# A change to a kernel

A Trainium2 kernel in raw Bass. Each change is traced through the code before it is run; then its result is given, and at the end why.

## The inputs

The reference program's inputs, by name, type and shape:

~~~text
x: float32 [8, 256, 288]
cond_1152: float32 [8, 288]
L0_cond_w_qkv: float32 [288, 864]
L0_cond_b_qkv: float32 [864]
L0_cond_w_proj: float32 [288, 288]
L0_cond_b_proj: float32 [288]
L0_cond_w_fc1: float32 [288, 1152]
L0_cond_b_fc1: float32 [1152]
L0_cond_w_fc2: float32 [1152, 288]
L0_cond_b_fc2: float32 [288]
L0_cond_w_ada: float32 [288, 1728]
L0_cond_b_ada: float32 [1728]
L1_cond_P: float32 [288, 64]
L1_cond_W: float32 [2016, 288]
L1_cond_b: float32 [2016]
~~~

## The kernel

This version passes the check below. Parts that the changes do not touch are left out, as marked.

~~~python
from contextlib import ExitStack
import numpy as np
import concourse.bass as bass
from concourse import mybir
B, N, D = 8, 256, 288
H = 16
HD = D // H
HID = 4 * D
R = 64
P128 = 128
KB, KP = 3, 96
NT = N // P128
FT = HID // P128
HG, GH = 4, 4
# ... lines 15 to 17 left out
PER_SAMPLE_SQ = 3
SQUARINGS = (B - 1) * PER_SAMPLE_SQ
QR_STEPS = R // B
LN_EPS = 1e-6
KIND = {"shift_a": 0, "scale_a": 1, "gate_a": 2, "shift_f": 3, "scale_f": 4, "gate_f": 5}
MOD = ["shift_a", "scale_a", "shift_f", "scale_f"]
WCHUNK = 4
CHUNKS = R // WCHUNK
Q4 = B // 2
def at_least(engine, semaphore, value):
    if isinstance(value, int) and value <= 0:
        return
    engine.wait_ge(semaphore, value)
# ... lines 31 to 33 left out
def build(nc, t):
# ... lines 35 to 37 left out
    with ctx:
        def sb(name, shape, dt=f32, where=ctx):
            return where.enter_context(nc.sbuf_tensor(name, shape, dt))
        def sem(name):
            return ctx.enter_context(nc.semaphore(name))
        ident = sb("ident", [P128, P128])
        sel = sb("sel", [P128, P128])
        wqkv_hi, wqkv_lo = sb("wqkv_hi", [KP, KB, 3 * D], f32r), sb("wqkv_lo", [KP, KB, 3 * D], f32r)
        wfc1_hi, wfc1_lo = sb("wfc1_hi", [KP, KB, HID], f32r), sb("wfc1_lo", [KP, KB, HID], f32r)
        wfc2_hi, wfc2_lo = sb("wfc2_hi", [P128, FT, D], f32r), sb("wfc2_lo", [P128, FT, D], f32r)
        wproj = sb("wproj", [P128, HG, D])
        bqk = sb("bqk", [P128, 6])
        bv = sb("bv", [P128, D])
        bfc1 = sb("bfc1", [P128, FT])
        bfc2 = sb("bfc2", [P128, D])
        mod = sb("mod", [KP, len(MOD) * KB, B])
# ... lines 54 to 60 stand in the diff
        striu = sb("striu", [R, R])
# ... lines 62 to 67 stand in the diff
            .rearrange("p (q k) -> p q k", q=Q4)
        rowmask = sb("rowmask", [KP, KB, R + 1])
        Pm = sb("Pm", [KP, KB, R + 1])
# ... lines 71 to 75 left out
        gates = sb("gates", [B, 2 * D])
        wada = sb("wada", [KP, KB, 6 * D], f32, setup_ctx)
        raw_qkv = sb("raw_qkv", [KP, KB, 3 * D], f32, setup_ctx)
        raw_fc1 = sb("raw_fc1", [KP, KB, HID], f32, setup_ctx)
        raw_fc2 = sb("raw_fc2", [P128, FT, D], f32, setup_ctx)
# ... lines 81 to 85 left out
        o_nrm = sb("o_nrm", [P128, HG, N])
        skew_ctx = ExitStack()
        wskew = sb("wskew", [KP, 3, KB, WCHUNK, R], f32, skew_ctx)
# ... lines 89 to 92 left out
        xa = sb("xa", [P128, NT, D])
        xb = sb("xb", [P128, NT, D])
# ... lines 95 to 98 left out
        h32 = sb("h32", [KP, KB, N])
        h1_hi, h1_lo = sb("h1_hi", [KP, KB, N], f32r), sb("h1_lo", [KP, KB, N], f32r)
        h2_hi, h2_lo = sb("h2_hi", [KP, KB, N], f32r), sb("h2_lo", [KP, KB, N], f32r)
# ... lines 102 to 108 stand in the diff
        gb2 = sb("gb2", [P128, D])
        gated = sb("gated", [P128, 2, D])
        rot_out = probs[0:R, 0:3, :, :, :].rearrange("p a b c n -> p (a b c n)")[:, 0:B * D]\
# ... lines 112 to 118 left out
        x3T = (h32[:], g32[0:KP])
        z_sb = (gated[0:R, 0, 0:N], gated[0:R, 1, 0:N])
        x_fin = (xa, xb)
# ... lines 122 to 141 stand in the diff
        def _(sp):
# ... lines 143 to 174 stand in the diff
            sp.wait_ge(S["gates_stored"], 16)
            load(gate_bc[:], gate_dram[0, :].partition_broadcast(P128), S["gate_in"])
            sp.wait_ge(S["ones_set"], 1)
            sp.wait_ge(S["setup_done"], 1)
# ... lines 179 to 195 left out
            def next_xa(n):
                sp.wait_ge(S["xn1"], n * NT)
                sp.dma_start(xa[:], t["x"][n]).then_inc(S["xa_in"], 16)
            def x3_to_scratch(n):
                sp.wait_ge(S["x3_out"], (n + 1) * NT)
                sp.dma_start(x3_dram[n], xb[:]).then_inc(S["x3_stored"], 16)
            def next_xb(n):
                sp.dma_start(gate_bc[:], gate_dram[bass.ds(n, 1), :].rearrange("o d -> (o d)")
                             .partition_broadcast(P128)).then_inc(S["gate_in"], 16)
                sp.wait_ge(S["x3_stored"], n * 16)
# ... lines 206 to 213 stand in the diff
                if not last_attention:
                    next_xa(i + 2)
                negmax(i + 1)
                x3_to_scratch(i)
                next_xb(i + 1)
# ... lines 219 to 240 left out
        def _(pe):
            def mm(out, lhsT, rhs, start, stop):
                return pe.matmul(out, lhsT, rhs, start=start, stop=stop)
            def mm3(out, lhsT, rhs, start, stop):
# ... lines 245 to 264 stand in the diff
                for f in range(2):
                    last = mm(out(slice(f * R, (f + 1) * R)), lhsT(slice(f * R, (f + 1) * R)),
                              rhs(slice(f * R, (f + 1) * R)), True, True)
# ... lines 268 to 281 stand in the diff
                                  lambda p: rhs[p, q, :])
                return last
            def turned(bk, src):
                for q in range(Q4):
                    last = halves(lambda p: bank[p, bk, q * R:(q + 1) * R], lambda p: src[p, q, :],
                                  lambda p: ident[p, p])
# ... lines 288 to 294 stand in the diff
                    if k == 1:
                        last = halves(lambda p: bank[p, 0, 0:Q4 * R], lambda p: ones[p, :],
                                      lambda p: X[p].rearrange("p b j -> p (b j)"))
                    elif k < EXP_ROUNDS - 1:
# ... lines 299 to 301 left out
                last.then_inc(S["exp_pe"], 1)
            def square(s):
                by_register(pe, S["exp_out"], s + EXP_ROUNDS, S["passed_pe"])
                per_sample(6, 0, XT, X)
                per_sample(6, Q4 * R, X, XT).then_inc(S["exp_pe"], 1)
            def qr(n, k, bk, o):
                pe.wait_ge(S["pivot_out"], n * QR_STEPS + (k + 1))
                for kb in range(KB):
                    mm(bank[0:KP, bk, o:o + R], pivot[:, kb:kb + 1].to_broadcast([KP, KP]), Pm[:, kb, 0:R],
                       kb == 0, kb == KB - 1)
                mm(bank[0:KP, bk, o + R:o + 2 * R], pivot[:, KB:KB + 1].to_broadcast([KP, KP]), Pm[:, 0, 0:R],
                   True, True).then_inc(S["dots_pe"], 1)
# ... lines 314 to 351 left out
            def qk(n, i):
# ... lines 353 to 363 left out
            def v(n):
                for tt in range(NT):
                    for kb in range(KB):
                        last = mm3(bank[:, tt, 0:D], (h1_hi[:, kb, tt * P128:(tt + 1) * P128],
                                                      h1_lo[:, kb, tt * P128:(tt + 1) * P128]),
                                   (wqkv_hi[:, kb, 2 * D:3 * D], wqkv_lo[:, kb, 2 * D:3 * D]), kb == 0, kb == KB - 1)
                    last.then_inc(S["v_pe"], 1)
            def max_scores(n, h):
# ... lines 372 to 381 left out
            def max_transpose(n):
                pe.wait_ge(S["max_out"], (n + 1) * H)
                pe.wait_ge(S["sr_out"], n * QR_STEPS + 5)
                for tt in range(NT):
                    last = pe.transpose(bank[0:H, 7, tt * P128:(tt + 1) * P128], rowmax[:, tt, :], ident[:])
                last.then_inc(S["maxt_pe"], 1)
            def scores(n, i):
                if i == 0:
                    pe.wait_ge(S["nm_in"], (n + 1) * 32)
                    pe.wait_ge(S["ones_in"], 16)
                if i >= 2:
                    pe.wait_ge(S["prob_out"], n * 8 + i - 1)
# ... lines 394 to 397 left out
                last.then_inc(S["st_pe"], 1)
            def pv(n, g):
                pe.wait_ge(S["prob_out"], n * 8 + 2 * g + 2)
# ... lines 401 to 408 stand in the diff
                        last = mm(bank[32 * j:32 * j + 32, 6 + g % 2, 0:N], v_aug[:, tt, h, :],
# ... lines 410 to 417 stand in the diff
                    for g in range(HG):
                        last = mm(bank[:, tt, 0:D], o_nrm[:, g, tt * P128:(tt + 1) * P128], wproj[:, g, :],
                                  g == 0, g == HG - 1)
                    last.then_inc(S["proj_pe"], 1)
# ... lines 422 to 424 left out
            def fc1(n, j):
                if j == 0:
                    pe.wait_ge(S["h2_out"], (n + 1) * KB)
                if j >= 2:
                    pe.wait_ge(S["gelu_out"], n * FT + j - 1)
# ... lines 430 to 434 left out
            def fc2(n, k):
                pe.wait_ge(S["glo_out"], n * FT + k + 1)
                for tt in range(NT):
                    last = mm3(bank[:, tt, 0:D], (g_hi[:, k % NG, tt * P128:(tt + 1) * P128],
# ... lines 439 to 549 stand in the diff
            pe.wait_ge(S["x2_out"], (n + 1) * NT)
            for j in range(1, FT):
                fc1(n, j)
# ... lines 553 to 579 left out
        def _(act):
            def split(raw, hi, arrived, done):
                act.wait_ge(S[arrived], 16)
                act.activation(hi[:], raw[:], ACT.Copy).then_inc(S[done], 1)
            def h1(n):
                for kb in range(KB):
                    act.wait_ge(S["h32_1"], n * KB + (kb + 1))
                    act.activation(h1_hi[:, kb, :], h32[:, kb, :], ACT.Copy).then_inc(S["hhi1"], 1)
            def qk(n):
# ... lines 589 to 594 left out
            def h2(n):
                for kb in range(KB):
                    act.wait_ge(S["h32_2"], n * KB + kb + 1)
                    act.activation(h2_hi[:, kb, :], h32[:, kb, :], ACT.Copy).then_inc(S["hhi2"], 1)
# ... lines 599 to 604 left out
            def o_copy(n, g):
                act.wait_ge(S["pv_pe"], n * HG + g + 1)
                at_least(act, S["nrm_out"], n * HG + g - 1 if g >= 1 else n * HG)
                act.activation(o_raw[:, g % 2, :], bank[:, 6 + g % 2, 0:N], ACT.Copy).then_inc(S["o_out"], 1)
            def attention(n, last_attention):
                for i in range(4):
                    exp(n, i)
                o_copy(n, 0)
                exp(n, 4)
                exp(n, 5)
# ... lines 615 to 623 stand in the diff
                    act.wait_ge(S["fc1_pe"], n * FT + j + 1)
                    if j >= NG:
                        act.wait_ge(S["fc2k_pe"], n * FT + j - 2)
                    act.activation(g32[:, j % NG, :], bank[:, 2 + j % 2, 0:N], ACT.Gelu_apprx_tanh,
                                   bias=bfc1[:, j:j + 1]).then_inc(S["gelu_out"], 1)
                    act.wait_ge(S["gelu_out"], n * FT + j + 1)
                    act.activation(g_hi[:, j % NG, :], g32[:, j % NG, :], ACT.Copy).then_inc(S["ghi_out"], 1)
            def step(i, last_attention):
                qk(i + 1)
                h2(i)
                gelu(i)
                attention(i + 1, last_attention)
            act.wait_ge(S["cond_in"], 16)
# ... lines 637 to 646 stand in the diff
            step(B - 2, True)
            h2(B - 1)
            gelu(B - 1)
            with act.Fori(0, B // 2) as i:
                for u in range(2):
                    act.wait_ge(S["t3_pe"], i * 2 + (u + 1))
                    act.activation(x3T[u][:, 2, :], bank[0:KP, 2 * u + 1, 0:N], ACT.Copy).then_inc(S["x3t_rest"], 1)
                for u in range(2):
                    act.wait_ge(S["z_pe"], i * 2 + (u + 1))
                    act.activation(z_sb[u], bank[0:R, 2 * u + 1, N:2 * N], ACT.Copy).then_inc(S["z_out"], 1)
        @block.gpsimd
        def _(pool):
            def rstd_of(w, n, mv_sem, eps_sem, out_sem):
                by_register(pool, mv_sem, (n + 1) * NT, S["passed_pool"])
# ... lines 661 to 664 left out
            def root(n, k):
                pool.wait_ge(S["sr_out"], n * QR_STEPS + (k + 1))
                pool.tensor_tensor(small[:, 0:1], sr[:, bass.ds(n * QR_STEPS + k, 1)], power[0:KP, 1:2],
                                   ALU.pow).then_inc(S["root_out"], 1)
            def x2_bias(n):
                pool.wait_ge(S["gate_in"], (n + 1) * 16)
                pool.tensor_tensor(gb2[:], gate_bc[:, D:2 * D], bfc2[:], ALU.mult).then_inc(S["gb2_out"], 1)
                pool.wait_ge(S["gb2_out"], n + 1)
                pool.wait_ge(S["xn2"], (n + 1) * NT)
                pool.tensor_tensor(xb[:], xb[:], gb2[:].unsqueeze(1).to_broadcast([P128, NT, D]),
                                   ALU.add).then_inc(S["x2b_out"], 1)
            def g_low(n, j):
# ... lines 677 to 706 stand in the diff
            pool.memset(power[:, 0:1], -0.5)
            pool.memset(power[:, 1:2], 0.5).then_inc(S["pool_set"], 1)
            pool.wait_ge(S["pool_set"], 1)
# ... lines 710 to 721 left out
        def _(dve):
            links = [0]
            def link(ins):
                links[0] += 1
                ins.then_inc(S["link"], 1)
                dve.wait_ge(S["link"], links[0])
            def split_low(raw, hi, lo, done, out):
                dve.wait_ge(S[done], 1)
                dve.tensor_tensor(lo[:], raw[:], hi[:].bitcast(f32), ALU.subtract).then_inc(S[out], 1)
# ... lines 731 to 742 stand in the diff
                    link(dve.tensor_tensor(As[:], XT[:], matrices(0), ALU.subtract))
                    last = dve.scalar_tensor_tensor(X[:], As[:], -1.0, As[:], ALU.mult, ALU.max)
                elif k == 1:
# ... lines 746 to 761 left out
            def square(s):
# ... lines 763 to 778 left out
            QR_1, QR_7 = bank[0:KP, 1, 384:384 + 2 * R], bank[0:KP, 7, 0:2 * R]
            def qr_first(n, k, where):
                dve.wait_ge(S["dots_pe"], n * QR_STEPS + (k + 1))
                dve.tensor_copy(sr[:], where).then_inc(S["sr_out"], 1)
                dve.wait_ge(S["sr_out"], n * QR_STEPS + (k + 1))
                qlink(n, k, 1, dve.tensor_scalar(hs, sr[:, bass.ds(n * QR_STEPS + (k + R), 1)], 0.0, 0.5, ALU.is_ge,
                                                 ALU.subtract))
            def qr_second(n, k):
# ... lines 787 to 843 left out
                    by_register(dve, stat_sem, n * NT + tt + 1, S["passed"])
                    dve.bn_aggr(mv[:, w, tt, :], stats[:, tt, :]).then_inc(mv_sem, 1)
            def norm_apply(n, w, x, rstd_sem, out_sem):
                dve.wait_ge(rstd_sem, n + 1)
                for tt in range(NT):
                    dve.tensor_scalar(xn[:, tt, :], x[:, tt, :], mv[:, w, tt, 0:1], rstd[:, w, tt:tt + 1],
                                      ALU.subtract, ALU.mult).then_inc(out_sem, 1)
# ... lines 851 to 855 left out
            def h1(n):
                dve.wait_ge(S["t1_pe"], n + 1)
                for kb in range(KB):
                    h32_of(n, kb, 0, 0, S["h32_1"])
            def h1_low(n):
                for kb in range(KB):
                    dve.wait_ge(S["hhi1"], n * KB + kb + 1)
                    dve.tensor_tensor(h1_lo[:, kb, :], h32[:, kb, :], h1_hi[:, kb, :].bitcast(f32),
                                      ALU.subtract).then_inc(S["h1_out"], 1)
            def h2(n):
# ... lines 866 to 871 stand in the diff
                                      ALU.subtract).then_inc(S["h2_out"], 1)
            def qk_low(n, i):
                nh = HEADS[i // 2]
                dve.wait_ge(S["qk_hi_out"], n * 6 + i + 1)
                dve.scalar_tensor_tensor(qk_lo[0:nh * HD, i, :], bank[0:nh * HD, 2 + i % 4, 0:N],
                                         bqk[0:nh * HD, i:i + 1], qk_hi[0:nh * HD, i, :].bitcast(f32),
                                         ALU.add, ALU.subtract).then_inc(S["qk_lo_out"], 1)
            def v_out(n):
                for tt in range(NT):
                    dve.wait_ge(S["v_pe"], n * NT + tt + 1)
                    dve.tensor_tensor(v_aug[:, tt, :, 0:HD], bank[:, tt, 0:D].rearrange("p (h d) -> p h d", d=HD),
                                      bv[:].rearrange("p (h d) -> p h d", d=HD), ALU.add).then_inc(S["v_out"], 1)
            def row_max(n, h):
                dve.wait_ge(S["max_pe"], n * H + h + 1)
                dve.tensor_reduce(rowmax[:, :, h], bank[:, 4 + h % 2, :].rearrange("p (t m) -> p t m", t=NT),
                                  AX.X, ALU.max).then_inc(S["max_out"], 1)
            def neg_max(n):
                dve.wait_ge(S["maxt_pe"], n + 1)
                at_least(dve, S["nm_in"], n * 32)
                dve.tensor_scalar(nm_hi[:], bank[0:H, 7, 0:N], -1.0, None, ALU.mult).then_inc(S["nmhi_out"], 1)
                dve.wait_ge(S["nmhi_out"], n + 1)
# ... lines 893 to 900 stand in the diff
                for tt in range(NT):
                    dve.wait_ge(S["proj_pe"], n * NT + tt + 1)
                    dve.tensor_tensor(gated[:, tt, :], bank[:, tt, 0:D], gate_bc[:, 0:D], ALU.mult).then_inc(S["gated1"], 1)
                for tt in range(NT):
                    dve.wait_ge(S["gated1"], n * NT + tt + 1)
                    dve.tensor_tensor(xb[:, tt, :], xb[:, tt, :], gated[:, tt, :], ALU.add).then_inc(S["x2_out"], 1)
            def x3(n):
                dve.wait_ge(S["fc2k_pe"], (n + 1) * FT)
                dve.wait_ge(S["x2b_out"], n + 1)
                for tt in range(NT):
                    dve.tensor_tensor(gated[:, tt, :], bank[:, tt, 0:D], gate_bc[:, D:2 * D], ALU.mult).then_inc(S["gated2"], 1)
# ... lines 912 to 1019 stand in the diff
                    dve.wait_ge(S["t3_pe"], i * 2 + (u + 1))
                    dve.tensor_copy(x3T[u][:, 0:2, :].rearrange("p a n -> p (a n)"),
                                    bank[0:KP, 2 * u, :]).then_inc(S["x3t_out"], 1)
                for u in range(2):
                    for tt in range(NT):
                        dve.wait_ge(S["rot_pe"], i * 4 + (2 * u + tt + 1))
                        dve.tensor_tensor(x_fin[u][:, tt, :], x_fin[u][:, tt, :], bank[:, 4 + 2 * u + tt, 0:D],
                                          ALU.add).then_inc(S["y_out"], 1)
def layouts(a):
# ... lines 1029 to 1041 left out
    for qk in range(2):
# ... lines 1043 to 1048 left out
    b_qk = np.zeros((P128, 6), f)
# ... lines 1050 to 1055 left out
    w_proj = np.zeros((HG, GH, 32, D), f)
    w_proj[:, :, :HD] = np.asarray(a["L0_cond_w_proj"]).reshape(HG, GH, HD, D)
    w_proj[0, 0, HD] = np.asarray(a["L0_cond_b_proj"])
# ... lines 1059 to 1064 left out
    iu, ju = np.triu_indices(R, k=1)
    w = np.zeros((D, R, R), f)
    w[:, ju, iu] = np.asarray(a["L1_cond_W"]).T
# ... lines 1068 to 1074 stand in the diff
        sel[m // 32 * 32 + HD, m] = 1
    o["sel"] = sel
    o["striu"] = np.triu(np.ones((R, R), f), 1)
    o["eye2"] = np.concatenate([np.eye(R, dtype=f), np.eye(R, dtype=f)])
    o["rowmask"] = blocks(np.tril(np.ones((D, R + 1), f)))
    o["thr"] = np.tile((2.0 ** np.arange(SQUARINGS)).astype(f), (P128, 1))
# ... lines 1081 to 1092 left out
~~~

## The check

Each version is built for the chip and then run in the instruction-level simulator with its race detector on. The run must end, and the outputs must be finite and agree with the reference within bounds. A version can fail by a data race, a semaphore race, a deadlock, NaN or inf, wrong values, a read of memory that it has not written, or a refusal by the build. The simulator fills memory that was never written with NaN and refuses most reads of bytes that still belong to an earlier tile.

## Change 1, to the kernel above

~~~diff
--- before.py
+++ after.py
@@ -54,7 +54,7 @@
         scond = sb("scond", [KP, KB, B])
         ones_r = sb("ones_r", [2, N], f32r)
         power = sb("power", [P128, 2])
-        bskew = sb("bskew", [P128, R])
+        bskew = sb("bskew", [P128, R // 2])
         thr = sb("thr", [P128, SQUARINGS])
         ones = sb("ones", [P128, R])
         eye2 = sb("eye2", [P128, R])
@@ -62,6 +62,7 @@
         bada = sb("bada", [KP, len(MOD) * KB])
         As, X, XT = (sb(n, [P128, Q4, R]) for n in ("As", "X", "XT"))
         keep = sb("keep", [P128, Q4, R], i32)
+        X_flat = X[:].rearrange("p q j -> p (q j)")
         norm1, scl = sb("norm1", [P128, Q4]), sb("scl", [P128, Q4])
         fi = sb("fi", [P128, SQUARINGS, Q4], i32)
         flags = keep[:].bitcast(f32).rearrange("p q r -> p (q r)")[:, 0:Q4 * SQUARINGS]\
@@ -102,7 +103,7 @@
         NS = 6
         qk_hi, qk_lo = sb("qk_hi", [6 * HD, NS, N], f32r), sb("qk_lo", [6 * HD, NS, N], f32r)
         o_raw = sb("o_raw", [P128, 2, N])
-        o_inv = sb("o_inv", [P128, 2, N])
+        o_inv = sb("o_inv", [P128, 2, NT, GH])
         rowmax = sb("rowmax", [P128, NT, H])
         nm_hi, nm_lo = sb("nm_hi", [H, N], f32r), sb("nm_lo", [H, N], f32r)
         gate_bc = sb("gate_bc", [P128, 2 * D])
@@ -122,20 +123,20 @@
         bank = ctx.enter_context(nc.psum_tensor("bank", [P128, 8, 512], f32))
         gate_dram = nc.dram_tensor("gate_scratch", (B, 2 * D), f32).ap()
         x3_dram = nc.dram_tensor("x3_scratch", (B, P128, NT, D), f32).ap()
-        names = """consts wada_in cond_in bias_in p_in qkv_in fc1_in fc2_in
-        silu ada_pe gates_pe ada_out gates_out gates_stored hi_qkv hi_fc1 hi_fc2 lo_qkv split_out ones_set ones_in pool_set
-        link setup_done skew_pe skew_out exp_pe exp_out exp_small keep_out passed passed_pe passed_pool
+        names = """consts ident_in wada_in wada_rest cond_in bias_in p_in qkv_in fc1_in fc2_in
+        silu ada_pe gates_pe ada_out gates_out gates_stored hi_qkv hi_fc1 hi_fc2 lo_qkv split_out adab_pe adab_out ones_set ones_in pool_set
+        link setup_done skew_pe skew_sum perm_pe skew_out exp_pe exp_out exp_small keep_out passed passed_pe passed_pool
         pivot_out dots_pe sr_out root_out qr_link refl_out fac_pe fac_out
         xa_in xb_in x3_stored gate_in
         stat1 stat2 mv1 mv2 eps1 eps2 rstd1 rstd2 xn1 xn2 t1_pe t2_pe h32_1 h32_2 hhi1 hhi2 h1_out h2_out
         qk_pe qk_hi_out qk_lo_out v_pe v_out max_pe max_out maxt_pe nmhi_out nm_out nm_in
-        st_pe prob_out pv_pe o_out bc_pe inv_out nrm_out proj_pe gated1 x2_out
+        st_pe prob_out pv_pe o_out sums_pe inv_out bc_pe nrm_out proj_pe gated1 x2_out
         gb2_out x2b_out fc1_pe gelu_out ghi_out glo_out fc2k_pe gated2 x3_out
         fin_in0 fin_in1 t3_pe x3t_out x3t_rest z_pe z_out rot_pe y_out y_stored"""
         S = {n: sem(n) for n in names.split()}
         stack_in = [sem(f"stack_in{i}") for i in range(6)]
         wskew_in = [sem(f"wskew_in{i}") for i in range(3)]
-        N_CONSTS = 8
+        N_CONSTS = 7
         EXP_ROUNDS = TAYLOR + 2
         block = ctx.enter_context(nc.Block())
         @block.sync
@@ -143,32 +144,35 @@
             def load(dst, src, s):
                 sp.dma_start(dst, src).then_inc(s, 16)
             load(scond[:], t["condT"], S["cond_in"])
-            load(wada[:], t["w_ada"], S["wada_in"])
+            load(wada[:, :, 0:2 * D], t["w_ada"][:, :, 0:2 * D], S["wada_in"])
             load(bada[:], t["b_ada"], S["wada_in"])
-            load(gates[:], t["b_gate"], S["wada_in"])
             load(xa[:], t["x"][0], S["xa_in"])
-            load(ident[:], t["ident"], S["consts"])
+            load(ident[:], t["ident"], S["ident_in"])
             load(raw_qkv[:], t["w_qkv"], S["qkv_in"])
-            load(sel[:], t["sel"], S["consts"])
+            load(wada[:, :, 2 * D:6 * D], t["w_ada"][:, :, 2 * D:6 * D], S["wada_rest"])
+            load(gates[:], t["b_gate"], S["wada_rest"])
+            load(raw_fc1[:], t["w_fc1"], S["fc1_in"])
+            load(bqk[:], t["b_qk"], S["bias_in"])
+            load(raw_fc2[:], t["w_fc2"], S["fc2_in"])
+            load(Pm[:], t["P"], S["consts"])
             load(rowmask[:], t["rowmask"], S["consts"])
-            load(thr[:], t["thr"], S["consts"])
-            load(bskew[:], t["b_skew"], S["consts"])
-            load(Pm[:], t["P"], S["consts"])
-            load(eye2[:], t["eye2"], S["consts"])
-            load(striu[:], t["striu"], S["consts"])
-            load(bqk[:], t["b_qk"], S["bias_in"])
-            load(bv[:], t["b_v"].partition_broadcast(P128), S["bias_in"])
-            load(raw_fc1[:], t["w_fc1"], S["fc1_in"])
-            load(raw_fc2[:], t["w_fc2"], S["fc2_in"])
-            load(bfc1[:], t["b_fc1"], S["bias_in"])
-            load(bfc2[:], t["b_fc2"].partition_broadcast(P128), S["bias_in"])
-            load(wproj[:], t["w_proj"], S["bias_in"])
-            load(xb[:], t["x"][0], S["xb_in"])
             def skew_load(c):
                 if c >= 3:
                     sp.wait_ge(S["skew_pe"], c - 2)
                 load(wskew[:, c % 3], t["w_skew"][:, :, c * WCHUNK:(c + 1) * WCHUNK, :], wskew_in[c % 3])
             for c in range(3):
+                skew_load(c)
+            load(sel[:], t["sel"], S["consts"])
+            load(thr[:], t["thr"], S["consts"])
+            load(bskew[:], t["b_skew"], S["consts"])
+            load(eye2[:], t["eye2"], S["consts"])
+            load(striu[:], t["striu"], S["consts"])
+            load(bv[:], t["b_v"].partition_broadcast(P128), S["bias_in"])
+            load(bfc1[:], t["b_fc1"], S["bias_in"])
+            load(bfc2[:], t["b_fc2"].partition_broadcast(P128), S["bias_in"])
+            load(wproj[:], t["w_proj"], S["bias_in"])
+            load(xb[:], t["x"][0], S["xb_in"])
+            for c in range(3, CHUNKS):
                 skew_load(c)
             sp.wait_ge(S["gates_out"], 1)
             load(gate_dram, gates[:], S["gates_stored"])
@@ -206,8 +210,6 @@
                 sp.dma_start(xb[:], t["x"][n]).then_inc(S["xb_in"], 16)
             stack(0)
             next_xa(1)
-            for c in range(3, CHUNKS):
-                skew_load(c)
             negmax(0)
             def step(i, last_attention):
                 stack(i + 1)
@@ -245,20 +247,19 @@
                 mm(out, lhsT[0], rhs[0], start, False)
                 mm(out, lhsT[0], rhs[1], False, False)
                 return mm(out, lhsT[1], rhs[0], False, stop)
-            def ada():
-                pe.wait_ge(S["silu"], 1)
-                pe.wait_ge(S["wada_in"], 48)
-                for m, name in enumerate(MOD):
+            def ada(m0, done):
+                for m in range(m0, m0 + 2):
                     for fb in range(KB):
-                        c = KIND[name] * D + fb * KP
+                        c = KIND[MOD[m]] * D + fb * KP
                         o = (m * KB + fb) * B
                         for kb in range(KB):
-                            last = mm(bank[0:KP, 2, o:o + B], wada[:, kb, c:c + KP], scond[:, kb, :],
+                            last = mm(bank[0:KP, 2 + m0 // 2, o:o + B], wada[:, kb, c:c + KP], scond[:, kb, :],
                                       kb == 0, kb == KB - 1)
-                last.then_inc(S["ada_pe"], 1)
+                last.then_inc(S[done], 1)
+            def gate_rows():
                 for g, name in enumerate(("gate_a", "gate_f")):
                     for kb in range(KB):
-                        last = mm(bank[0:B, 3 + g, 0:D], scond[:, kb, :],
+                        last = mm(bank[0:B, 4 + g, 0:D], scond[:, kb, :],
                                   wada[:, kb, KIND[name] * D:(KIND[name] + 1) * D], kb == 0, kb == KB - 1)
                 last.then_inc(S["gates_pe"], 1)
             def halves(out, lhsT, rhs):
@@ -268,14 +269,21 @@
                 return last
             def skew(c):
                 pe.wait_ge(wskew_in[c % 3], 16 * (c // 3 + 1))
-                at_least(pe, S["skew_out"], c - 1)
-                for jj in range(WCHUNK):
+                for jj in range(0, WCHUNK, 2):
                     for kb in range(KB):
-                        for f in range(2):
-                            last = mm(bank[f * R:(f + 1) * R, 6 + c % 2, jj:Q4 * WCHUNK:WCHUNK],
-                                      wskew[:, c % 3, kb, jj, :], scond[:, kb, f * Q4:(f + 1) * Q4],
-                                      kb == 0, kb == KB - 1)
+                        pair = (c * WCHUNK + jj) // 2
+                        last = mm(bank[:, 6, pair:B * R // 2:R // 2],
+                                  wskew[:, c % 3, kb, jj:jj + 2, :].rearrange("p j i -> p (j i)"), scond[:, kb, :],
+                                  kb == 0, kb == KB - 1)
                 last.then_inc(S["skew_pe"], 1)
+            def skew_place():
+                pe.wait_ge(S["skew_sum"], 1)
+                for odd in range(2):
+                    for f in range(2):
+                        half = slice(odd * R, (odd + 1) * R)
+                        last = mm(bank[f * R:(f + 1) * R, 7 - odd, 0:Q4 * R // 2], ident[half, half],
+                                  X_flat[half, f * Q4 * R // 2:(f + 1) * Q4 * R // 2], True, True)
+                last.then_inc(S["perm_pe"], 1)
             def per_sample(bk, o, lhsT, rhs):
                 for q in range(Q4):
                     last = halves(lambda p: bank[p, bk, o + q * R:o + (q + 1) * R], lambda p: lhsT[p, q, :],
@@ -288,7 +296,7 @@
                 return last
             def exp_round(k):
                 if k == 0:
-                    pe.wait_ge(S["skew_out"], CHUNKS)
+                    pe.wait_ge(S["skew_out"], 1)
                     last = turned(0, XT)
                 else:
                     pe.wait_ge(S["exp_out"], k)
@@ -401,8 +409,10 @@
                 if g == 0:
                     pe.wait_ge(S["v_out"], (n + 1) * NT)
                     pe.wait_ge(S["nm_out"], n + 1)
+                if g == 1:
+                    pe.wait_ge(S["sr_out"], n * QR_STEPS + 6)
                 if g >= 2:
-                    pe.wait_ge(S["inv_out"], n * HG + g - 1)
+                    pe.wait_ge(S["nrm_out"], n * HG + g - 1)
                 for tt in range(NT):
                     for j in range(GH):
                         h = GH * g + j
@@ -410,8 +420,18 @@
                                   probs[:, h // 2 % 4, h % 2, tt, :], tt == 0, tt == NT - 1)
                 last.then_inc(S["pv_pe"], 1)
             def sums(n, g):
-                pe.wait_ge(S["o_out"], n * HG + g + 1)
-                mm(bank[:, 6 + g % 2, N:2 * N], sel[:], o_raw[:, g % 2, :], True, True).then_inc(S["bc_pe"], 1)
+                pe.wait_ge(S["o_out"], n * HG + (g + 1))
+                for tt in range(NT):
+                    last = mm(bank[:, 6 + g % 2, N + tt * GH:N + (tt + 1) * GH],
+                              o_raw[:, g % 2, tt * P128:(tt + 1) * P128], sel[:, 0:P128:32], True, True)
+                last.then_inc(S["sums_pe"], 1)
+            def spread(n, g):
+                pe.wait_ge(S["inv_out"], n * HG + (g + 1))
+                for tt in range(NT):
+                    for j in range(GH):
+                        last = mm(bank[32 * j:32 * j + 32, 6 + g % 2, N + tt * P128:N + (tt + 1) * P128],
+                                  o_inv[:, g % 2, tt, j:j + 1].to_broadcast([P128, 32]), ident[:], True, True)
+                last.then_inc(S["bc_pe"], 1)
             def proj(n):
                 pe.wait_ge(S["nrm_out"], (n + 1) * HG)
                 for tt in range(NT):
@@ -439,111 +459,106 @@
                                                   g_lo[:, k % NG, tt * P128:(tt + 1) * P128]),
                                (wfc2_hi[:, k, :], wfc2_lo[:, k, :]), k == 0, k == FT - 1)
                 last.then_inc(S["fc2k_pe"], 1)
-            def attention(n, first, last_attention):
-                def exp_of_first(*rounds):
-                    for k in rounds if first else ():
-                        exp_round(k)
+            def attention(n, last_attention):
                 scores(n, 0)
                 scores(n, 1)
-                exp_of_first(0)
-                if not first:
-                    pe.wait_ge(S["x3_out"], n * NT)
-                qr(n, 5, 1, 384)
+                qr(n, 5, 7, 0)
                 scores(n, 2)
-                exp_of_first(1)
                 scores(n, 3)
-                exp_of_first(2)
                 pv(n, 0)
-                exp_of_first(3)
                 scores(n, 4)
-                exp_of_first(4)
                 scores(n, 5)
-                exp_of_first(5)
+                sums(n, 0)
+                at_least(pe, S["x3_out"], n * NT)
+                qr(n, 6, 1, 384)
                 pv(n, 1)
-                exp_of_first(6)
-                sums(n, 0)
-                qr(n, 6, 1, 384)
-                exp_of_first(7)
+                spread(n, 0)
                 scores(n, 6)
                 if not last_attention:
-                    if first:
-                        pe.wait_ge(S["exp_out"], 8)
                     pe.wait_ge(S["sr_out"], n * QR_STEPS + 7)
                     t1(n + 1)
                 scores(n, 7)
-                if first:
-                    pe.wait_ge(S["h32_1"], 2 * KB)
-                exp_of_first(8, 9)
+                sums(n, 1)
                 pv(n, 2)
-                exp_of_first(10)
-                sums(n, 1)
+                spread(n, 1)
                 if not last_attention:
                     pe.wait_ge(S["h32_1"], (n + 2) * KB)
                 qr(n, 7, 1, 384)
-                exp_of_first(11)
+                sums(n, 2)
                 pv(n, 3)
-                sums(n, 2)
+                spread(n, 2)
                 sums(n, 3)
+            MAX_HEADS = [(), (0, 1), (2, 3), (4, 5), (6, 7), (8, 9), (10, 11, 12), (13, 14, 15), ()]
             def step(i, last_attention):
                 n = i + 1
-                pe.wait_ge(S["inv_out"], n * HG)
+                qk(n, 0)
+                spread(i, 3)
+                qk(n, 1)
+                pe.wait_ge(S["sr_out"], n * QR_STEPS)
                 proj(i)
                 qr(n, 0, 7, 0)
-                for k in range(3):
-                    qk(n, k)
-                qr(n, 1, 7, 0)
-                for k in range(3, 6):
+                for k in range(2, 6):
                     qk(n, k)
                 pe.wait_ge(S["qk_lo_out"], n * 6 + 4)
                 t2(i)
+                qr(n, 1, 7, 0)
                 pe.wait_ge(S["x2_out"], (i + 1) * NT)
                 v(n)
-                qr(n, 2, 7, 0)
                 pe.wait_ge(S["qk_lo_out"], n * 6 + 6)
                 fc1(i, 0)
                 for j in range(1, FT):
                     fc1(i, j)
                     if j == 2:
                         pe.wait_ge(S["v_out"], (n + 1) * NT)
+                    if j == FT - 1:
+                        max_transpose(n)
                     if j >= 2:
                         fc2(i, j - 2)
-                    max_scores(n, 2 * j - 2)
-                    max_scores(n, 2 * j - 1)
-                    if j in (2, 4):
+                    for h in MAX_HEADS[j]:
+                        max_scores(n, h)
+                    if j in (1, 3, 5):
                         qr(n, 2 + j // 2, 7, 0)
-                    if j in (1, 3, 5):
-                        square(i * PER_SAMPLE_SQ + j // 2)
-                max_transpose(n)
+                    if j in (2, 4, 6):
+                        square(i * PER_SAMPLE_SQ + (j // 2 - 1))
                 fc2(i, FT - 2)
                 fc2(i, FT - 1)
-                attention(n, False, last_attention)
-            ada()
-            pe.wait_ge(S["consts"], 16 * N_CONSTS)
+                attention(n, last_attention)
+            pe.wait_ge(S["silu"], 1)
+            pe.wait_ge(S["wada_in"], 32)
+            ada(0, "ada_pe")
+            pe.wait_ge(S["ident_in"], 16)
             t1(0)
+            pe.wait_ge(S["wada_rest"], 32)
+            ada(2, "adab_pe")
+            gate_rows()
             pe.wait_ge(S["lo_qkv"], 1)
             pe.wait_ge(S["gates_out"], 1)
             for k in range(6):
                 qk(0, k)
-            v(0)
-            pe.wait_ge(S["pool_set"], 1)
-            pe.wait_ge(S["v_out"], NT)
             for c in range(CHUNKS):
                 skew(c)
-                if c == 0:
-                    pe.wait_ge(S["qk_lo_out"], 6)
-                max_scores(0, c)
-                if c % 3 == 2:
-                    qr(0, c // 3, 1, 384)
-            pe.wait_ge(S["skew_out"], CHUNKS)
+                if c % 4 == 2:
+                    qr(0, c // 4, 1, 384)
+            pe.wait_ge(S["sr_out"], 4)
+            v(0)
+            skew_place()
+            pe.wait_ge(S["pool_set"], 1)
+            pe.wait_ge(S["consts"], 16 * N_CONSTS)
+            pe.wait_ge(S["v_out"], NT)
+            qr(0, 4, 1, 384)
+            for h in range(H):
+                if h < EXP_ROUNDS:
+                    exp_round(h)
+                max_scores(0, h)
+            pe.wait_ge(S["exp_out"], EXP_ROUNDS)
             max_transpose(0)
-            attention(0, True, False)
+            attention(0, False)
             with pe.Fori(0, B - 2) as i:
                 step(i, False)
-            def last_step():
-                i, n = B - 2, B - 1
-                step(i, True)
-            last_step()
+            step(B - 2, True)
             n = B - 1
+            spread(n, 3)
+            pe.wait_ge(S["sr_out"], R)
             proj(n)
             t2(n)
             fc1(n, 0)
@@ -615,9 +630,9 @@
                 o_copy(n, 1)
                 exp(n, 6)
                 exp(n, 7)
-                o_copy(n, 2)
                 if not last_attention:
                     h1(n + 1)
+                o_copy(n, 2)
                 o_copy(n, 3)
             def gelu(n):
                 for j in range(FT):
@@ -637,10 +652,10 @@
             act.activation(scond[:], scond[:], ACT.Silu).then_inc(S["silu"], 1)
             split(raw_qkv, wqkv_hi, "qkv_in", "hi_qkv")
             h1(0)
+            split(raw_fc1, wfc1_hi, "fc1_in", "hi_fc1")
+            split(raw_fc2, wfc2_hi, "fc2_in", "hi_fc2")
             act.wait_ge(S["bias_in"], 16 * 5)
             qk(0)
-            split(raw_fc1, wfc1_hi, "fc1_in", "hi_fc1")
-            split(raw_fc2, wfc2_hi, "fc2_in", "hi_fc2")
             attention(0, False)
             with act.Fori(0, B - 2) as i:
                 step(i, False)
@@ -677,30 +692,20 @@
                 pool.wait_ge(S["ghi_out"], n * FT + j + 1)
                 pool.tensor_tensor(g_lo[:, j % NG, :], g32[:, j % NG, :], g_hi[:, j % NG, :].bitcast(f32),
                                    ALU.subtract).then_inc(S["glo_out"], 1)
-            def normalize(n, g):
-                pool.wait_ge(S["inv_out"], n * HG + (g + 1))
-                pool.tensor_tensor(o_nrm[:, g, :], o_raw[:, g % 2, :], o_inv[:, g % 2, :],
-                                   ALU.mult).then_inc(S["nrm_out"], 1)
             def attention(n, last_attention):
                 if not last_attention:
                     rstd_of(0, n + 1, S["mv1"], S["eps1"], S["rstd1"])
-                root(n, 5)
-                normalize(n, 0)
-                root(n, 6)
-                normalize(n, 1)
-                root(n, 7)
-                normalize(n, 2)
-                normalize(n, 3)
+                for k in range(5, 8):
+                    root(n, k)
             def step(i, last_attention):
                 n = i + 1
                 root(n, 0)
                 rstd_of(1, i, S["mv2"], S["eps2"], S["rstd2"])
                 root(n, 1)
                 x2_bias(i)
-                root(n, 2)
                 for j in range(FT):
                     g_low(i, j)
-                    if j in (2, 4):
+                    if j in (1, 3, 5):
                         root(n, 2 + j // 2)
                 attention(n, last_attention)
             pool.memset(ones[:], 1.0)
@@ -731,12 +736,16 @@
             eye_q = eye2[:].unsqueeze(1).to_broadcast([P128, Q4, R])
             def matrices(bk, o=0):
                 return bank[:, bk, o:o + Q4 * R].rearrange("p (q j) -> p q j", j=R)
-            def skew(c):
-                cols = slice(c * WCHUNK, (c + 1) * WCHUNK)
-                dve.wait_ge(S["skew_pe"], c + 1)
-                dve.tensor_tensor(XT[:, :, cols], bank[:, 6 + c % 2, 0:Q4 * WCHUNK].rearrange("p (q j) -> p q j", q=Q4),
-                                  bskew[:, cols].unsqueeze(1).to_broadcast([P128, Q4, WCHUNK]),
-                                  ALU.add).then_inc(S["skew_out"], 1)
+            def skew_sum():
+                dve.wait_ge(S["skew_pe"], CHUNKS)
+                dve.tensor_tensor(X_flat.rearrange("p (b k) -> p b k", b=B),
+                                  bank[:, 6, 0:B * R // 2].rearrange("p (b k) -> p b k", b=B),
+                                  bskew[:].unsqueeze(1).to_broadcast([P128, B, R // 2]), ALU.add).then_inc(S["skew_sum"], 1)
+                dve.wait_ge(S["perm_pe"], 1)
+                for odd in range(2):
+                    last = dve.tensor_copy(XT[:, :, odd:R:2],
+                                           bank[:, 7 - odd, 0:Q4 * R // 2].rearrange("p (q k) -> p q k", q=Q4))
+                last.then_inc(S["skew_out"], 1)
             def exp_round(k):
                 dve.wait_ge(S["exp_pe"], k + 1)
                 if k == 0:
@@ -866,6 +875,7 @@
                 dve.wait_ge(S["t2_pe"], n + 1)
                 for kb in range(KB):
                     h32_of(n, kb, 4, 2, S["h32_2"])
+            def h2_low(n):
                 for kb in range(KB):
                     dve.wait_ge(S["hhi2"], n * KB + kb + 1)
                     dve.tensor_tensor(h2_lo[:, kb, :], h32[:, kb, :], h2_hi[:, kb, :].bitcast(f32),
@@ -893,8 +903,13 @@
                 dve.scalar_tensor_tensor(nm_lo[:], bank[0:H, 7, 0:N], -1.0, nm_hi[:].bitcast(f32), ALU.mult,
                                          ALU.subtract).then_inc(S["nm_out"], 1)
             def inverse(n, g):
+                dve.wait_ge(S["sums_pe"], n * HG + (g + 1))
+                dve.reciprocal(o_inv[:, g % 2].rearrange("p t j -> p (t j)"),
+                               bank[:, 6 + g % 2, N:N + NT * GH]).then_inc(S["inv_out"], 1)
+            def normalize(n, g):
                 dve.wait_ge(S["bc_pe"], n * HG + (g + 1))
-                dve.reciprocal(o_inv[:, g % 2, :], bank[:, 6 + g % 2, N:2 * N]).then_inc(S["inv_out"], 1)
+                dve.tensor_tensor(o_nrm[:, g, :], o_raw[:, g % 2, :], bank[:, 6 + g % 2, N:2 * N],
+                                  ALU.mult).then_inc(S["nrm_out"], 1)
             def x2(n):
                 dve.wait_ge(S["gate_in"], (n + 1) * 16)
                 dve.wait_ge(S["xb_in"], (n + 1) * 16)
@@ -912,108 +927,116 @@
                 for tt in range(NT):
                     dve.wait_ge(S["gated2"], n * NT + tt + 1)
                     dve.tensor_tensor(xb[:, tt, :], xb[:, tt, :], gated[:, tt, :], ALU.add).then_inc(S["x3_out"], 1)
-            def attention(n, first, last_attention):
-                def exp_of_first(*rounds):
-                    for k in rounds if first else ():
-                        exp_round(k)
+            def attention(n, last_attention):
                 if not last_attention:
                     norm_stats(n + 1, 0, xa, S["stat1"], S["mv1"])
                     norm_apply(n + 1, 0, xa, S["rstd1"], S["xn1"])
-                exp_of_first(0)
-                qr_first(n, 5, QR_1)
+                qr_first(n, 5, QR_7)
                 qr_second(n, 5)
-                exp_of_first(1, 2, 3, 4, 5, 6)
                 inverse(n, 0)
                 qr_first(n, 6, QR_1)
+                normalize(n, 0)
                 qr_second(n, 6)
-                exp_of_first(7)
                 if not last_attention:
                     h1(n + 1)
-                exp_of_first(8, 9, 10)
                 inverse(n, 1)
-                qr_first(n, 7, QR_1)
-                exp_of_first(11)
+                normalize(n, 1)
                 if not last_attention:
                     h1_low(n + 1)
+                qr_first(n, 7, QR_1)
                 inverse(n, 2)
-                qr_second(n, 7)
+                normalize(n, 2)
                 inverse(n, 3)
             def step(i, last_attention):
                 n = i + 1
+                normalize(i, 3)
+                qr_second(i, 7)
+                qk_low(n, 0)
+                qk_low(n, 1)
                 x2(i)
                 qr_first(n, 0, QR_7)
                 norm_stats(i, 1, xb, S["stat2"], S["mv2"])
-                qk_low(n, 0)
+                qk_low(n, 2)
                 qr_second(n, 0)
-                qk_low(n, 1)
                 norm_apply(i, 1, xb, S["rstd2"], S["xn2"])
-                qk_low(n, 2)
+                for k in range(3, 6):
+                    qk_low(n, k)
+                h2(i)
                 qr_first(n, 1, QR_7)
-                qk_low(n, 3)
+                h2_low(i)
+                v_out(n)
                 qr_second(n, 1)
-                qk_low(n, 4)
-                qk_low(n, 5)
-                h2(i)
-                v_out(n)
-                qr_first(n, 2, QR_7)
                 for h in range(H):
                     row_max(n, h)
-                    if h in (0, 4, 8):
+                    if h in (1, 5, 9):
+                        qr_first(n, 2 + h // 4, QR_7)
+                    if h in (2, 6, 10):
                         qr_second(n, 2 + h // 4)
-                    if h in (3, 7):
-                        qr_first(n, 3 + h // 4, QR_7)
-                    if h in (1, 5, 9):
-                        square(i * PER_SAMPLE_SQ + h // 4)
+                    if h in (3, 7, 12):
+                        square(i * PER_SAMPLE_SQ + (h // 4 if h < 12 else 2))
                 neg_max(n)
                 x3(i)
-                attention(n, False, last_attention)
+                attention(n, last_attention)
             dve.memset(ones_r[:].bitcast(f32), 1.0).then_inc(S["ones_set"], 1)
             norm_stats(0, 0, xa, S["stat1"], S["mv1"])
-            dve.wait_ge(S["wada_in"], 48)
-            dve.wait_ge(S["ada_pe"], 1)
-            link(dve.tensor_tensor(mod[:], bank[0:KP, 2, 0:len(MOD) * KB * B].rearrange("p (m b) -> p m b", b=B),
-                                   bada[:].unsqueeze(2).to_broadcast([KP, len(MOD) * KB, B]), ALU.add))
-            for m in (1, 3):
-                link(dve.tensor_scalar(mod[:, m * KB:(m + 1) * KB, :], mod[:, m * KB:(m + 1) * KB, :], 1.0, None, ALU.add))
+            def modulation(m0, done):
+                dve.wait_ge(S[done], 1)
+                rows = slice(m0 * KB, (m0 + 2) * KB)
+                link(dve.tensor_tensor(mod[:, rows, :],
+                                       bank[0:KP, 2 + m0 // 2, m0 * KB * B:(m0 + 2) * KB * B]
+                                       .rearrange("p (m b) -> p m b", b=B),
+                                       bada[:, rows].unsqueeze(2).to_broadcast([KP, 2 * KB, B]), ALU.add))
+                scale = mod[:, (m0 + 1) * KB:(m0 + 2) * KB, :]
+                link(dve.tensor_scalar(scale, scale, 1.0, None, ALU.add))
+            norm_apply(0, 0, xa, S["rstd1"], S["xn1"])
+            dve.wait_ge(S["wada_in"], 32)
+            modulation(0, "ada_pe")
+            h1(0)
+            split_low(raw_qkv, wqkv_hi, wqkv_lo, "hi_qkv", "lo_qkv")
+            h1_low(0)
+            dve.wait_ge(S["wada_rest"], 32)
+            modulation(2, "adab_pe")
             dve.wait_ge(S["gates_pe"], 1)
-            dve.tensor_tensor(gates[:].rearrange("p (g d) -> p g d", g=2), bank[0:B, 3:5, 0:D],
+            dve.tensor_tensor(gates[:].rearrange("p (g d) -> p g d", g=2), bank[0:B, 4:6, 0:D],
                               gates[:].rearrange("p (g d) -> p g d", g=2), ALU.add).then_inc(S["gates_out"], 1)
-            norm_apply(0, 0, xa, S["rstd1"], S["xn1"])
-            split_low(raw_qkv, wqkv_hi, wqkv_lo, "hi_qkv", "lo_qkv")
-            h1(0)
-            h1_low(0)
+            split_low(raw_fc1, wfc1_hi, wfc1_lo, "hi_fc1", "split_out")
             dve.wait_ge(S["consts"], 16 * N_CONSTS)
+            dve.wait_ge(S["ident_in"], 16)
             pivot_of(slice(0, 1))
             dve.wait_ge(S["bias_in"], 16 * 5)
             for k in range(6):
                 qk_low(0, k)
-            split_low(raw_fc1, wfc1_hi, wfc1_lo, "hi_fc1", "split_out")
             split_low(raw_fc2, wfc2_hi, wfc2_lo, "hi_fc2", "split_out")
             dve.wait_ge(S["split_out"], 2)
             dve.memset(v_aug[:], 1.0).then_inc(S["setup_done"], 1)
             dve.wait_ge(S["setup_done"], 1)
+            for k in range(4):
+                qr_first(0, k, QR_1)
+                qr_second(0, k)
             v_out(0)
-            for c in range(CHUNKS):
-                skew(c)
-                row_max(0, c)
-                if c % 3 == 2:
-                    qr_first(0, c // 3, QR_1)
-                    qr_second(0, c // 3)
+            skew_sum()
+            qr_first(0, 4, QR_1)
+            qr_second(0, 4)
+            for h in range(H):
+                if h < EXP_ROUNDS:
+                    exp_round(h)
+                row_max(0, h)
             neg_max(0)
-            attention(0, True, False)
+            attention(0, False)
             with dve.Fori(0, B - 2) as i:
                 step(i, False)
             step(B - 2, True)
             n = B - 1
+            normalize(n, 3)
+            qr_second(n, 7)
             x2(n)
             norm_stats(n, 1, xb, S["stat2"], S["mv2"])
             norm_apply(n, 1, xb, S["rstd2"], S["xn2"])
             h2(n)
+            h2_low(n)
             dve.tensor_copy(small[0:1, 11:12], small[0:1, 0:1]).then_inc(S["fac_out"], 1)
             for k in range(FT + 3):
                 factor(k)
-                if k == FT:
-                    x3_at = k
             x3(n)
             with dve.Fori(0, B // 2) as i:
                 for u in range(2):
@@ -1068,7 +1091,7 @@
     o["w_skew"] = np.ascontiguousarray(w.reshape(KB, KP, R, R).transpose(1, 0, 2, 3))
     b = np.zeros((R, R), f)
     b[iu, ju] = np.asarray(a["L1_cond_b"])
-    o["b_skew"] = np.concatenate([b, b])
+    o["b_skew"] = np.concatenate([b[:, 0::2], b[:, 1::2]])
     o["ident"] = np.eye(P128, dtype=f)
     sel = np.zeros((P128, P128), f)
     for m in range(P128):
~~~

### Trace

1. Hunks in order.
 - `bskew` becomes [128, 32]; new view `X_flat`, X as [128, 256].
 - `o_inv` becomes [128, 2, 2, 4].
 - Semaphores `ident_in wada_rest adab_pe adab_out skew_sum perm_pe sums_pe` are added; `N_CONSTS` is 7.
 - SP loads are reordered, `wada` is split, and all skew loads move ahead of the gates.
 - PE: `ada` split over banks 2 and 3, gates in banks 4 and 5, skew in bank 6, new `skew_place` in banks 7 and 6, and a wait of 1 on `skew_out`.
 - PE: `pv` waits, `sums`, new `spread`, `attention`, `step`, prologue and tail.
 - ACT: `o_copy(2)` after `h1`; fc splits before `qk(0)`.
 - Pool: `normalize` removed, roots moved.
 - DVE: `skew_sum`, `h2_low`, `inverse`, `normalize`, and new orders.
 - Host: `b_skew` is split into even and odd columns.

2. Load counts. `consts` receives Pm, rowmask, sel, thr, bskew, eye2 and striu: 7, so 112 is the full count. `wada_in` has wada's first part and bada: 32. `wada_rest` has the second part and gates: 32. `bias_in` has bqk, bv, bfc1, bfc2 and wproj: 80. Every wait asks for the full total, as the Trainium skill's DMA page requires. `ada(0)` reads kinds 0 and 1, columns below 2*D, which is the first load.

3. Can SP block itself? `skew_load(3)` waits for `skew_pe` 1, and everything needed before `skew(0)` must be ahead of it. `qk(0,k)` needs qkv, ident and biases; all are earlier in SP order. The gates path and `ones_in` come after the last skew load, but PE reaches `scores` only later. `qr(0, c//4)` occurs at c = 2, 6, 10, 14 with k = 0..3 and needs DVE pivots. DVE gives the first of them once consts and ident are in and reaches the others after `setup_done`, which needs the fc splits, whose loads are earlier too. Pool's prologue lines are left out; only roots 0 to 4 are needed from it. No cycle appears.

4. Skew arithmetic. `pair = (c*4+jj)//2` runs 0..31. `pair:256:32` names 8 columns, matching rhs `scond[:, kb, :]` of 8. M is 2*64 = 128. The three kb matmuls of one pair are consecutive, so a later start clearing bank 6's bits cannot harm a finished group. wskew slot c%3 is reloaded only at `skew_pe` >= c-2, after chunk c-3.

5. `skew_sum` waits for all 16 chunks, then adds bskew to columns b*32+k: rows 0..63 hold even j and rows 64..127 odd j, as the new host concatenation does. It has one PSUM input. `skew_place` takes half `odd`, samples f*4..f*4+3, to partitions f*64. Odd 0 goes to bank 7 and odd 1 to bank 6, so the two row tiles never share a bank, the collision the skill's PSUM page warns of. The copies to `XT[:, :, odd:R:2]` restore j. X is rewritten by exp round 0 only after `perm_pe` and `exp_pe`. Bank 6 is overwritten only after `skew_sum`. Closed.

6. Do the two XT copies share one increment safely? Only the second increments `skew_out`; DVE is stated to be strict FIFO, and the second copy finishes behind the first. Accepted.

7. Prologue banks. `ada` uses banks 2 and 3, gates 4 and 5; `qk(0)` waits for `gates_out`, which DVE issues after both modulations. `v(0)` writes banks 0 and 1: `sr_out` 4 covers the last QR_1 read and, earlier on DVE, the t1 reads. `qr(0,4)` follows `v_out` NT. `exp_round(0)` turns into bank 0 while DVE may read bank 1; round 1 needs `exp_out` 1, after that read. `max_transpose(0)` writes bank 7 after `exp_out` 12, beyond `skew_out`. `max_scores` lost its explicit `qk_lo_out` 6 wait, but `v_out` follows `qk_low` 0..5 in DVE order. PE reads Pm on `pivot_out`, which DVE raises after waiting for consts.

8. New normalisation. `sums`: lhsT is 128 by 128 tokens, rhs `sel[:, 0:P128:32]` is 4 columns, each with its one at row 32j+18, so [token, j] gets head j's sum. Two tt give 8 columns at N. `reciprocal` has 8 in and 8 out. `spread`: an inverse column broadcast to M = 32 against ident gives inv[n] on partitions 32j..32j+31. The same full row group serves all four column tiles. A broadcast lhsT is the form `qr` has with pivot. `normalize` multiplies SBUF by one PSUM operand on DVE; leaving it on Pool would have been illegal.

9. Attention, n = 0 and n = 3. `qr(n,5,7,0)` follows scores 0, whose `nm_in` wait lies past both neg_max reads of bank 7. `pv(n,1)` writes bank 7 after `sr_out` n*8+6. `sums(0)` waits o_out, then `qr(6)`, `pv(1)`, `spread(0)` on inv_out. DVE has inverse 0, qr_first 6, normalize 0: matching. `pv(2)` overwrites bank 6 after nrm_out n*4+1 and `pv(3)` bank 7 after n*4+2. `o_copy` 2 and 3 guard o_raw with the same counts. o_inv slot 0 is rewritten by inverse 2 after normalize 0 waited `bc_pe` 1.

10. Deadlock around h1. ACT does exp 6, exp 7, h1(n+1), o_copy 2. PE gives t1 before scores 7; DVE h1 follows qr_second 6; `sums(1)` needs only o_copy 1, before exp 6. `spread(1)` needs inverse 1, after h1. `qr(7)` waits h32_1, then `sums(2)` waits o_copy 2, which follows ACT's h1. DVE's h1_low precedes qr_first 7. The order closes.

11. Step start. PE does `qk(n,0)`, `spread(i,3)`, `qk(n,1)`, `sr_out` n*8, `proj(i)`. DVE does normalize(i,3), qr_second(i,7), qk_low 0 and 1, x2. Exps of sample i ended before `pv(i,3)`, so score banks are free. proj waits for nrm_out (i+1)*4, which also frees bank 7 for `qr(n,0,7,0)`. `qr_second(i,7)` gives the pivot; Pool's root 7 is in its attention. qr(n,1) on PE sits after t2, and DVE's qr_first(n,1) after h2: consistent. Pool root(n,1) precedes x2_bias and needs that same read; no back dependency.

12. The fc1 loop, FT = 9. MAX_HEADS covers 0..15 once. j=1: heads 0,1 then qr 2; DVE reads it at h=1 and finishes at h=2; Pool roots after g_low 1, which needs fc1(1), already issued. j=2: heads 2,3, square 0, met at h=3. j=3 and j=5: qr 3 and 4 at h=5 and 9. j=4: square 1 at h=7. j=6: heads 10..12, square 2 at h=12, before head 13. `fc2(j-2)` needs g_low j-2; any root ahead of it on Pool is one whose `qr` PE has already issued. At j=8 max_transpose waits for max_out 16 and sr_out n*8+5, both already due from DVE.

13. Is h32 safe with h2_low postponed? Its next writer is DVE's h1(n+1): h2_low waits for ACT's reads, and h2_low's own reads are covered by `h2_out`, which PE waits for in fc1 before the `fc2k_pe` that DVE's x3 waits for ahead of that h1. Tail: `spread(7,3)`, `sr_out` 64, proj; DVE normalizes before x2. Consistent.

14. Left-out lines might use the old o_inv extent, alias wskew or wait on an altered semaphore; no printed line does. The riskiest new access is `spread` overwriting the columns that `inverse` reads, closed by `pe.wait_ge(S["inv_out"], n * HG + (g + 1))`; then the bank 7 reuse by `pv(n,1)`, closed by its `sr_out` wait. No fault was met, so the forecast is a pass.

Verdict before the run: it passes the check (chance of passing: 80 in 100).

### Result

The version passed the check.

## Why change 1 passed

A near version failed with a data race:

~~~text
PsumBankConflict: PSUM bank conflict (core 0): PE WRITE(bank) and the earlier PE WRITE(bank) both use PSUM bank 7, partitions 0-31, and nothing orders them: the earlier instruction is PE instruction #233 and engine PE is only synchronized with PE instructions through #232. PSUM collision: two Tensor Engine matmuls from different row tiles (stationary operands at SBUF partitions 0 and 64, tiling mode 64x64) write the same PSUM bank quadrant (partitions 0-63 and 0-63) without ordering. The PE array runs different row tiles of one tiling mode concurrently; on trn2 this is NRT error 1004 (PSUM_COLLISION) at 4 or more fp32 columns per matmul and silently wrong sums at 1-2 columns.
[cut]
~~~

From that version to this one:

~~~diff
--- before.py
+++ after.py
@@ -282,5 +282,5 @@
                     for f in range(2):
                         half = slice(odd * R, (odd + 1) * R)
-                        last = mm(bank[f * R:(f + 1) * R, 7, odd:Q4 * R:2], ident[half, half],
+                        last = mm(bank[f * R:(f + 1) * R, 7 - odd, 0:Q4 * R // 2], ident[half, half],
                                   X_flat[half, f * Q4 * R // 2:(f + 1) * Q4 * R // 2], True, True)
                 last.then_inc(S["perm_pe"], 1)
@@ -743,5 +743,8 @@
                                   bskew[:].unsqueeze(1).to_broadcast([P128, B, R // 2]), ALU.add).then_inc(S["skew_sum"], 1)
                 dve.wait_ge(S["perm_pe"], 1)
-                dve.tensor_copy(XT[:], matrices(7)).then_inc(S["skew_out"], 1)
+                for odd in range(2):
+                    last = dve.tensor_copy(XT[:, :, odd:R:2],
+                                           bank[:, 7 - odd, 0:Q4 * R // 2].rearrange("p (q k) -> p q k", q=Q4))
+                last.then_inc(S["skew_out"], 1)
             def exp_round(k):
                 dve.wait_ge(S["exp_pe"], k + 1)
~~~

The riskiest place is `skew_place`. It sends each partition half of `X_flat` (0 to 63 or 64 to 127), as the moving operand against the stationary `ident[half, half]`, to both output halves, so for one output half the two values of `odd` use different row tiles.

The near version sent both to bank 7, interleaved by `odd:Q4 * R:2`. Disjoint columns gave no protection. Its message reports row tiles at partitions 0 and 64, mode 64x64, both writing partitions 0-63 of bank 7 unordered. It names no source line, but those stationary starts and output partitions match `f = 0` with `odd = 0` and `odd = 1`.

The rule is in the message and in the Trainium skill's PSUM page: different row tiles must not write the same bank and quadrant at the same time. Queue order does not prevent it.

Here `bank[f * R:(f + 1) * R, 7 - odd, 0:Q4 * R // 2]` gives each row tile its own bank. Within one `odd`, the two `f` outputs use the same row tile and different quadrants. Bank 6's earlier skew sums are already read, because PE waits `pe.wait_ge(S["skew_sum"], 1)`. Two DVE copies with `odd:R:2` then restore the column order.

Each matmul writes 128 fp32 columns, so by the message's threshold of 4 the near version would raise error 1004 on trn2; not run on a chip.

The trace in hindsight. Step 5 decided it: "the two row tiles never share a bank" is the very property the near version lacked. One statement is too narrow: step 3 says of Pool's prologue that "only roots 0 to 4 are needed from it", but DVE's `norm_apply(0, 0, xa, S["rstd1"], S["xn1"])` also waits for `rstd1` to reach 1, which Pool's `rstd_of` must raise there. The forecast did not turn on it.

Step 3 leaned on Pool's left-out prologue, step 9 on the left-out `negmax` body for what `nm_in` covers, and step 7 on left-out exponential and `pivot_of` lines; its 12 rounds come from the removed `exp_of_first` calls, since `TAYLOR` is not printed. Step 6 inferred that the first copy is done when the second increments `skew_out`.

The pass settles these for the simulator and its race detector only.

To carry over. When a change places matmul results from stationary operands in different partition halves, check that different row tiles do not write the same PSUM bank and quadrant unordered; disjoint or interleaved columns do not separate them.
